# A change to a kernel

A Trainium2 kernel in raw Bass. Each change is traced through the code before it is run; then its result is given, and at the end why.

## The reference

~~~python
import numpy as np
import jax
import jax.numpy as jnp
def _softmax(x, axis=-1):
    return jax.nn.softmax(x, axis=axis)
def _gelu(x):
    return jax.nn.gelu(x, approximate=True)
def _silu(x):
    return jax.nn.silu(x)
def _sigmoid(x):
    return jax.nn.sigmoid(x)
def _layernorm(x, axis=-1, eps=1e-05):
    m = jnp.mean(x, axis=axis, keepdims=True)
    v = jnp.var(x, axis=axis, keepdims=True)
    return (x - m) / jnp.sqrt(v + eps)
def _scatter_add(tgt, idx, src, axis=0):
    return tgt.at[idx].add(src)
def _segment_sum(src, seg, n):
    return jax.ops.segment_sum(src, seg, n)
kernel_name = 'mk_rec_standalone_d1_rec_r8_4c93f6'
def setup_inputs(seed: int=0):
    np.random.seed(seed)
    _w = jnp.asarray
    def _rec_inputs():
        import jax
        import jax.numpy as jnp
        _rk = jax.random.key(seed)
        r_x = jax.random.bernoulli(jax.random.fold_in(_rk, 1), 0.0009984, (1024, 10202)).astype(jnp.float32)
        return r_x
    r_x = _rec_inputs()
    def _L0_rec_setup():
        import jax, jax.numpy as jnp
        import numpy as np
        VOCAB = 10202
        DIM = 32
        BATCH = 512
        key = jax.random.key(seed)
        k1, k2 = jax.random.split(key)
        x = (jax.random.uniform(k1, (BATCH, VOCAB), dtype=jnp.float32) < 0.001).astype(jnp.float32)
        w = jax.random.normal(k2, (VOCAB, DIM), dtype=jnp.float32) * 0.05
        b = jnp.zeros((DIM,), dtype=jnp.float32)
        return {'x': x, 'w': w, 'b': b}
    _L0_rec_all = _L0_rec_setup()
    _L0_rec_in = {k: v for k, v in _L0_rec_all.items() if k in ('w', 'b')}
    del _L0_rec_all
    return {'r_x': r_x, 'L0_rec_w': _L0_rec_in['w'], 'L0_rec_b': _L0_rec_in['b']}
def reference(r_x, L0_rec_w, L0_rec_b):
    import jax
    import jax.numpy as jnp
    def _L0_rec_ref(x, w, b):
        import jax, jax.numpy as jnp
        import numpy as np
        VOCAB = 10202
        DIM = 32
        BATCH = 512
        h = jax.nn.sigmoid(x @ w + b)
        y_pred = jax.nn.sigmoid(h @ w.T)
        return y_pred
    y = _L0_rec_ref(r_x, L0_rec_w, L0_rec_b)
    return y
_drawn_inputs = setup_inputs
def setup_inputs(seed=0):
    import zlib
    import numpy as np
    out = dict(_drawn_inputs(seed))
    spreads = {'L0_rec_b': (0.0, 2.0)}
    factors = {'r_x': 8.0}
    for name, (base, spread) in spreads.items():
        noise = np.random.default_rng([zlib.crc32(name.encode()), seed]).standard_normal(out[name].shape)
        drawn = base * np.exp(spread * noise) if base else spread * noise
        out[name] = jnp.asarray(drawn.astype(out[name].dtype))
    for name, factor in factors.items():
        out[name] = (out[name] * factor).astype(out[name].dtype)
    return out
~~~

## The kernel

This version passes the check below.

~~~python
import concourse.bass as bass
from concourse import mybir
from contextlib import ExitStack
def rec_autoencoder(nc: bass.Bass, x: bass.AP, w: bass.AP, b: bass.AP, y: bass.AP):
    f32 = mybir.dt.float32
    bf16 = mybir.dt.bfloat16
    ALU = mybir.AluOpType
    ACT = mybir.ActivationFunctionType
    ROWS, V = x.shape
    D = w.shape[1]
    P = 128
    GROUPS = P // D
    TILES = ROWS // P
    BLOCKS = -(-V // P)
    LAST = V - (BLOCKS - 1) * P
    ROUND = 4
    ROUNDS = BLOCKS // ROUND
    CHUNK_ROUNDS = 4
    CHUNK = CHUNK_ROUNDS * ROUND * P
    CHUNKS = ROUNDS // CHUNK_ROUNDS
    BANK = 512
    PAIR = 2 * BANK
    PAIRS = -(-V // PAIR)
    STACKED = 3
    BEHIND = 3
    LAG = 2
    TURNED = 4
    FILL = 8
    FILLS = BLOCKS // FILL
    assert V > (PAIRS - 1) * PAIR and BLOCKS % (ROUND * CHUNK_ROUNDS) == 0 and ROUNDS == 2 * PAIRS
    x_tiles = x.rearrange("(t p) v -> t p v", p=P)
    y_tiles = y.rearrange("(t p) v -> t p v", p=P)
    def chunk_cols(c):
        return slice(c * CHUNK, min(V, (c + 1) * CHUNK))
    def pair_cols(k):
        return slice(k * PAIR, min(V, (k + 1) * PAIR))
    ctx = ExitStack()
    with ctx:
        def sb(name, shape, dt=f32):
            return ctx.enter_context(nc.sbuf_tensor(name, shape, dt))
        def pb(name, shape):
            return ctx.enter_context(nc.psum_tensor(name, shape, f32))
        def sem(name):
            return ctx.enter_context(nc.semaphore(name))
        x_sb = sb("x_sb", [P, 2 * CHUNKS, CHUNK])
        y_sb = sb("y_sb", [P, PAIRS, PAIR])
        w_sb = sb("w_sb", [P, BLOCKS, D])
        stack_a = sb("stack_a", [P, BLOCKS * P], bf16)
        stack_b = sb("stack_b", [P, BLOCKS * P], bf16)
        turned = sb("turned", [P, TURNED, ROUND * P])
        quarters = sb("quarters", [P, P])
        h_sb = sb("h_sb", [P, 2, P])
        h_rest = sb("h_rest", [P, P])
        h_mid = sb("h_mid", [P, P], bf16)
        h_a = sb("h_a", [P, 2, P], bf16)
        h_b = sb("h_b", [P, 2, P], bf16)
        bias = sb("bias", [P, 1])
        warm = sb("warm", [1, 1])
        ident = sb("ident", [P, P])
        ident_bf = sb("ident_bf", [P, P], bf16)
        same_d = sb("same_d", [P, P])
        parts = y_sb[:, :, :].rearrange("p a b -> p (a b)").bitcast(bf16)
        part_a = parts[:, 0:BLOCKS * P].rearrange("p (c g d) -> p c g d", g=GROUPS, d=D)
        part_b = parts[:, BLOCKS * P:2 * BLOCKS * P].rearrange("p (c g d) -> p c g d", g=GROUPS, d=D)
        w_rest = stack_b[:, 0:2 * BLOCKS * D].bitcast(f32).rearrange("p (c d) -> p c d", d=D)
        turn_ps = [pb(f"turn_ps{i}", [P, BANK]) for i in range(2)]
        sum_ps = [pb(f"sum_ps{i}", [P, BANK]) for i in range(2)]
        logit_ps = [pb(f"logit_ps{i}", [P, PAIR]) for i in range(2)]
        w_loaded = sem("w_loaded")
        w_padded = sem("w_padded")
        bias_loaded = sem("bias_loaded")
        x_loaded = [sem(f"x_loaded{i}") for i in range(2 * CHUNKS)]
        consts_ready = sem("consts_ready")
        pool_step = sem("pool_step")
        part1_ready = sem("part1_ready")
        rest_ready = sem("rest_ready")
        part2_ready = sem("part2_ready")
        part3_ready = sem("part3_ready")
        part_act = sem("part_act")
        w_turned = sem("w_turned")
        w_stacked_dve = sem("w_stacked_dve")
        w_stacked_act = sem("w_stacked_act")
        round_turned = sem("round_turned")
        round_copied = sem("round_copied")
        round_summed = sem("round_summed")
        quarters_copied = sem("quarters_copied")
        sum_ready = sem("sum_ready")
        h_ready = sem("h_ready")
        h_split = sem("h_split")
        logits_ready = sem("logits_ready")
        probs_ready = sem("probs_ready")
        stored = [sem(f"stored{i}") for i in range(PAIRS)]
        def fill_bank(f):
            return logit_ps[f // 2 % 2][:, :].bitcast(bf16)[:, f % 2 * FILL * P:(f % 2 + 1) * FILL * P]
        def fill_stack(f):
            stack = stack_a if f < FILLS else stack_b
            return stack[:, f % FILLS * FILL * P:(f % FILLS + 1) * FILL * P]
        def fills_after(t, r):
            at = PAIRS * t + r // 2 - BEHIND
            return [2 * at, 2 * at + 1] if r % 2 and 0 <= at < FILLS else []
        block = ctx.enter_context(nc.Block())
        @block.sync
        def _(sp):
            def load(t, parity, c):
                cols = chunk_cols(c)
                slot = parity * CHUNKS + c
                sp.dma_start(x_sb[:, slot, 0:cols.stop - cols.start],
                             x_tiles[t, :, cols]).then_inc(x_loaded[slot], 16)
            def store(t, k):
                cols = pair_cols(k)
                sp.wait_ge(probs_ready, PAIRS * t + k + 1)
                sp.dma_start(y_tiles[t, :, cols],
                             y_sb[:, k, 0:cols.stop - cols.start]).then_inc(stored[k], 16)
            def tile_step(t, parity, loads, stores, late_stores):
                for r in range(ROUNDS):
                    if loads and r % CHUNK_ROUNDS == CHUNK_ROUNDS - 1:
                        sp.wait_ge(round_turned, ROUNDS * t + r + 1)
                        load(t + 2, parity, r // CHUNK_ROUNDS)
                    if r % 2:
                        k = r // 2
                        if k < BEHIND and late_stores:
                            store(t - 2, PAIRS - BEHIND + k)
                        if k >= BEHIND and stores:
                            store(t - 1, k - BEHIND)
            sp.wait_ge(w_padded, 1)
            sp.dma_start(w_sb[:, 0:BLOCKS - 1, :],
                         w[0:(BLOCKS - 1) * P, :].rearrange("(c p) d -> p c d", p=P)).then_inc(w_loaded, 16)
            sp.dma_start(w_sb[0:LAST, BLOCKS - 1, :], w[(BLOCKS - 1) * P:V, :]).then_inc(w_loaded, 16)
            for c in range(CHUNKS):
                load(0, 0, c)
            for g in range(GROUPS):
                sp.dma_start(bias[g * D:(g + 1) * D, 0:1], b.rearrange("(d o) -> d o", o=1)).then_inc(bias_loaded, 16)
            for c in range(CHUNKS):
                load(1, 1, c)
            tile_step(0, 0, True, False, False)
            tile_step(1, 1, True, True, False)
            with sp.Fori(0, (TILES - 4) // 2) as i:
                for e in range(2):
                    tile_step(2 * i + 2 + e, e, True, True, True)
            for t in range(TILES - 2, TILES):
                tile_step(t, t % 2, False, True, True)
            for k in range(BEHIND):
                store(TILES - 2, PAIRS - BEHIND + k)
            for k in range(PAIRS):
                store(TILES - 1, k)
            for k in range(PAIRS):
                sp.wait_ge(stored[k], 16 * TILES)
        @block.gpsimd
        def _(pool):
            steps = [0]
            def step(ins):
                steps[0] += 1
                ins.then_inc(pool_step, 1)
                pool.wait_ge(pool_step, steps[0])
            nc.gpsimd.memset(w_sb[:, BLOCKS - 1, :], 0.0).then_inc(w_padded, 1)
            step(nc.gpsimd.memset(ident[:, :], 0.0))
            step(nc.gpsimd.affine_select(out=ident[:, :], in_=ident[:, :], compare_op=ALU.not_equal, fill=1.0,
                                         base=0, pattern=[[-1, P]], channel_multiplier=1))
            nc.gpsimd.tensor_copy(ident_bf[:, :], ident[:, :])
            step(nc.gpsimd.memset(same_d[:, :], 0.0))
            for g in range(GROUPS):
                v = same_d[:, :].rearrange("p (g d) -> p g d", d=D)
                ins = nc.gpsimd.affine_select(out=v, in_=v, compare_op=ALU.not_equal, fill=1.0,
                                              base=-g * D, pattern=[[0, GROUPS], [-1, D]], channel_multiplier=1)
                if g < GROUPS - 1:
                    step(ins)
            ins.then_inc(consts_ready, 1)
            pool.wait_ge(part2_ready, 1)
            nc.gpsimd.tensor_tensor(part_b[:, :, 0, :], w_rest, part_a[:, :, 1, :], ALU.subtract).then_inc(part3_ready, 1)
            def split_h(t, parity, n, reuse):
                c = [0]
                def then(ins):
                    c[0] += 1
                    ins.then_inc(pool_step, 1)
                    pool.wait_ge(pool_step, n + c[0])
                a, bb, h = h_a[:, parity, :], h_b[:, parity, :], h_sb[:, parity, :]
                pool.wait_ge(h_ready, t + 1)
                if reuse:
                    pool.wait_ge(logits_ready, PAIRS * (t - 1))
                then(nc.gpsimd.tensor_copy(a, h))
                then(nc.gpsimd.tensor_tensor(h_rest[:, :], h, a, ALU.subtract))
                then(nc.gpsimd.tensor_copy(h_mid[:, :], h_rest[:, :]))
                then(nc.gpsimd.tensor_tensor(bb, h_rest[:, :], h_mid[:, :], ALU.subtract))
                nc.gpsimd.tensor_copy(bb[0:D], a[0:D]).then_inc(h_split, 1)
                nc.gpsimd.tensor_copy(bb[2 * D:3 * D], h_mid[2 * D:3 * D, :]).then_inc(h_split, 1)
                nc.gpsimd.tensor_copy(a[2 * D:4 * D], h_mid[2 * D:4 * D, :]).then_inc(h_split, 1)
            STEPS = 4
            base = steps[0]
            for t in range(TILES):
                split_h(t, t % 2, base + STEPS * t, t >= 2)
        @block.scalar
        def _(act):
            def decode(t, k, first):
                cols = pair_cols(k)
                n = cols.stop - cols.start
                act.wait_ge(logits_ready, PAIRS * t + k + 1)
                if not first:
                    act.wait_ge(stored[k], 16 * t)
                nc.scalar.activation(y_sb[:, k, 0:n], logit_ps[k % 2][:, 0:n],
                                     ACT.Sigmoid).then_inc(probs_ready, 1)
            def encode(t, parity, reuse):
                act.wait_ge(sum_ready, t + 1)
                if reuse:
                    act.wait_ge(h_split, STACKED * (t - 1))
                nc.scalar.activation(h_sb[:, parity, :], sum_ps[parity][:, 0:P], ACT.Sigmoid,
                                     bias=bias[:, 0:1]).then_inc(h_ready, 1)
            def fill(f):
                act.wait_ge(w_turned, f + 1)
                nc.scalar.copy(fill_stack(f), fill_bank(f)).then_inc(w_stacked_act, 1)
            def tile_step(t, parity, decodes, late_decodes):
                for k in range(PAIRS):
                    if k == 1:
                        encode(t - 1, parity, late_decodes)
                    if k < BEHIND and late_decodes:
                        decode(t - 2, PAIRS - BEHIND + k, False)
                    if k >= BEHIND and decodes:
                        decode(t - 1, k - BEHIND, not late_decodes)
            act.wait_ge(consts_ready, 1)
            nc.scalar.activation(warm[0:1, 0:1], ident[0:1, 0:1], ACT.Sigmoid)
            act.wait_ge(w_loaded, 32)
            nc.scalar.copy(part_a[:, :, 2, :], w_sb[:, :, :]).then_inc(part_act, 1)
            nc.scalar.copy(part_b[:, :, 1, :], w_sb[:, :, :]).then_inc(part_act, 1)
            act.wait_ge(rest_ready, 1)
            nc.scalar.copy(part_a[:, :, 3, :], w_rest).then_inc(part_act, 1)
            nc.scalar.copy(part_b[:, :, 3, :], w_rest).then_inc(part_act, 1)
            act.wait_ge(part3_ready, 1)
            nc.scalar.copy(part_b[:, :, 2, :], part_b[:, :, 0, :]).then_inc(part_act, 1)
            for f in range(1, 2 * FILLS, 2):
                fill(f)
            act.wait_ge(bias_loaded, 16 * GROUPS)
            for k in range(PAIRS):
                if k == 1:
                    encode(0, 0, False)
                if k >= BEHIND:
                    decode(0, k - BEHIND, True)
            for k in range(PAIRS):
                if k == 1:
                    encode(1, 1, False)
                if k < BEHIND:
                    decode(0, PAIRS - BEHIND + k, True)
                else:
                    decode(1, k - BEHIND, False)
            with act.Fori(0, (TILES - 4) // 2) as i:
                for e in range(2):
                    tile_step(2 * i + 3 + e, e, True, True)
            for t in (TILES - 1,):
                tile_step(t, (t - 1) % 2, True, True)
            decode(TILES - 2, PAIRS - BEHIND, False)
            encode(TILES - 1, (TILES - 1) % 2, True)
            for k in range(PAIRS - BEHIND + 1, PAIRS):
                decode(TILES - 2, k, False)
            for k in range(PAIRS):
                decode(TILES - 1, k, False)
        @block.vector
        def _(dve):
            def copy_round(t, r, first):
                slot = r % TURNED
                dve.wait_ge(round_turned, ROUNDS * t + r + 1)
                if not (first and r < TURNED):
                    dve.wait_ge(round_summed, ROUNDS * t + r + 1 - TURNED)
                if r < ROUNDS - 1:
                    nc.vector.tensor_copy(turned[:, slot, :], turn_ps[r % 2][:, :]).then_inc(round_copied, 1)
                else:
                    full = (ROUND - 1) * P
                    nc.vector.tensor_copy(turned[:, slot, 0:full], turn_ps[r % 2][:, 0:full])
                    nc.vector.tensor_copy(turned[0:LAST, slot, full:], turn_ps[r % 2][0:LAST, full:]).then_inc(round_copied, 1)
            def copy_quarters(t, parity, first):
                dve.wait_ge(round_summed, ROUNDS * (t + 1))
                if not first:
                    dve.wait_ge(sum_ready, t)
                nc.vector.tensor_copy(quarters[:, :], sum_ps[parity][:, 0:P]).then_inc(quarters_copied, 1)
            def tile_step(t, parity, first):
                for r in range(ROUNDS):
                    copy_round(t, r, False)
                    if r == LAG - 1:
                        copy_quarters(t - 1, 1 - parity, first)
            def fill(f):
                dve.wait_ge(w_turned, f + 1)
                nc.vector.tensor_copy(fill_stack(f), fill_bank(f)).then_inc(w_stacked_dve, 1)
            dve.wait_ge(w_loaded, 32)
            nc.vector.tensor_copy(part_a[:, :, 0, :], w_sb[:, :, :]).then_inc(part1_ready, 1)
            dve.wait_ge(part1_ready, 1)
            nc.vector.tensor_tensor(w_rest, w_sb[:, :, :], part_a[:, :, 0, :], ALU.subtract).then_inc(rest_ready, 1)
            for r in range(ROUNDS):
                copy_round(0, r, True)
                if r == 1:
                    dve.wait_ge(rest_ready, 1)
                    nc.vector.tensor_copy(part_a[:, :, 1, :], w_rest).then_inc(part2_ready, 1)
                for f in fills_after(0, r)[0:1]:
                    fill(f)
            for r in range(ROUNDS):
                copy_round(1, r, False)
                if r == LAG - 1:
                    copy_quarters(0, 0, True)
                for f in fills_after(1, r)[0:1]:
                    fill(f)
            with dve.Fori(0, (TILES - 2) // 2) as i:
                for e in range(2):
                    tile_step(2 * i + 2 + e, e, False)
            copy_quarters(TILES - 1, (TILES - 1) % 2, False)
        @block.tensor
        def _(pe):
            def turn(t, parity, r):
                bank = turn_ps[r % 2]
                slot = parity * CHUNKS + r // CHUNK_ROUNDS
                for j in range(ROUND):
                    at = (r % CHUNK_ROUNDS * ROUND + j) * P
                    n = P if (r, j) != (ROUNDS - 1, ROUND - 1) else LAST
                    ins = nc.tensor.transpose(bank[0:n, j * P:(j + 1) * P], x_sb[:, slot, at:at + n], ident[:, :])
                ins.then_inc(round_turned, 1)
            def add_round(parity, r):
                for j in range(ROUND):
                    n = P if (r, j) != (ROUNDS - 1, ROUND - 1) else LAST
                    ins = nc.tensor.matmul(sum_ps[parity][j * D:(j + 1) * D, 0:P], w_sb[0:n, ROUND * r + j, :],
                                           turned[0:n, r % TURNED, j * P:(j + 1) * P],
                                           start=(r == 0), stop=(r == ROUNDS - 1))
                ins.then_inc(round_summed, 1)
            def add_quarters(t, parity):
                pe.wait_ge(quarters_copied, t + 1)
                nc.tensor.matmul(sum_ps[parity][:, 0:P], same_d[:, :], quarters[:, :],
                                 start=True, stop=True).then_inc(sum_ready, 1)
            def decode(t, parity, k, free):
                if k == 0:
                    pe.wait_ge(h_split, STACKED * (t + 1))
                if free:
                    pe.wait_ge(probs_ready, PAIRS * t + k - 1)
                cols = pair_cols(k)
                for at in range(cols.start, cols.stop, BANK):
                    n = min(BANK, cols.stop - at)
                    out = logit_ps[k % 2][:, at - cols.start:at - cols.start + n]
                    nc.tensor.matmul(out, h_a[:, parity, :], stack_a[:, at:at + n], start=True, stop=False)
                    ins = nc.tensor.matmul(out, h_b[:, parity, :], stack_b[:, at:at + n], start=False, stop=True)
                ins.then_inc(logits_ready, 1)
            def fill(f):
                if f == 0:
                    pe.wait_ge(part_act, 3)
                    pe.wait_ge(part2_ready, 1)
                if f == FILLS:
                    pe.wait_ge(part_act, 5)
                    pe.wait_ge(part3_ready, 1)
                if f >= 4:
                    pe.wait_ge(w_stacked_act if f % 2 else w_stacked_dve, f // 2 - 1)
                part = part_a if f < FILLS else part_b
                for j in range(FILL):
                    lhs = part[:, f % FILLS * FILL + j, :, :].rearrange("p g d -> p (g d)")
                    ins = nc.tensor.transpose(fill_bank(f)[:, j * P:(j + 1) * P], lhs, ident_bf[:, :])
                ins.then_inc(w_turned, 1)
            def round_step(t, parity, use, r, started, reuse):
                if r % CHUNK_ROUNDS == 0:
                    pe.wait_ge(x_loaded[parity * CHUNKS + r // CHUNK_ROUNDS], 16 * use)
                if started or r >= LAG:
                    pe.wait_ge(round_copied, ROUNDS * t + r + 1 - LAG)
                turn(t, parity, r)
                if r >= LAG:
                    if r == LAG and reuse:
                        pe.wait_ge(h_ready, t - 1)
                    add_round(parity, r - LAG)
                elif started:
                    add_round(1 - parity, ROUNDS - LAG + r)
                if r == LAG + 1 and started:
                    add_quarters(t - 1, 1 - parity)
            pe.wait_ge(consts_ready, 1)
            for r in range(ROUNDS):
                if r == LAG:
                    pe.wait_ge(w_loaded, 32)
                round_step(0, 0, 1, r, False, False)
                for f in fills_after(0, r):
                    fill(f)
            for r in range(ROUNDS):
                round_step(1, 1, 1, r, True, False)
                for f in fills_after(1, r):
                    fill(f)
                if r % 2 and r // 2 >= BEHIND:
                    if r // 2 == BEHIND:
                        pe.wait_ge(w_stacked_dve, FILLS)
                        pe.wait_ge(w_stacked_act, FILLS)
                    decode(0, 0, r // 2 - BEHIND, r // 2 - BEHIND >= 2)
            with pe.Fori(0, (TILES - 2) // 2) as i:
                for e in range(2):
                    t = 2 * i + 2 + e
                    for r in range(ROUNDS):
                        round_step(t, e, i + 2, r, True, True)
                        if r % 2 and r // 2 < BEHIND:
                            decode(t - 2, e, PAIRS - BEHIND + r // 2, True)
                        if r % 2 and r // 2 >= BEHIND:
                            decode(t - 1, 1 - e, r // 2 - BEHIND, True)
            last = (TILES - 1) % 2
            pe.wait_ge(round_copied, ROUNDS * TILES)
            for r in range(ROUNDS - LAG, ROUNDS):
                add_round(last, r)
            decode(TILES - 2, 1 - last, PAIRS - BEHIND, True)
            add_quarters(TILES - 1, last)
            for k in range(PAIRS - BEHIND + 1, PAIRS):
                decode(TILES - 2, 1 - last, k, True)
            for k in range(PAIRS):
                decode(TILES - 1, last, k, True)
_INS = ['r_x', 'L0_rec_w', 'L0_rec_b']
def kernel(**inputs):
    import numpy as _np
    import concourse.bacc as _bacc
    from concourse import mybir as _mybir
    from concourse.bass_utils import run_bass_kernel_spmd as _run
    nc = _bacc.Bacc("TRN2", target_bir_lowering=False, num_devices=1)
    arrays, args = {}, []
    for name in _INS:
        a = _np.ascontiguousarray(inputs[name])
        arrays[f"in_{name}_dram"] = a
        args.append(nc.dram_tensor(f"in_{name}_dram", a.shape, _mybir.dt.from_np(a.dtype), kind="ExternalInput").ap())
    shape = inputs['r_x'].shape
    args.append(nc.dram_tensor("out_0_dram", shape, _mybir.dt.float32, kind="ExternalOutput").ap())
    rec_autoencoder(nc, *args)
    r = _run(nc, [arrays], core_ids=[0])
    return r.results[0]["out_0_dram"]
~~~

## The check

Each version is built for the chip and then run in the instruction-level simulator with its race detector on. The run must end, and the outputs must be finite and agree with the reference within bounds. A version can fail by a data race, a semaphore race, a deadlock, NaN or inf, wrong values, a read of memory that it has not written, or a refusal by the build. The simulator fills memory that was never written with NaN and refuses most reads of bytes that still belong to an earlier tile.

## Change 1, to the kernel above

~~~diff
--- before.py
+++ after.py
@@ -43,7 +43,7 @@
         def sem(name):
             return ctx.enter_context(nc.semaphore(name))
         x_sb = sb("x_sb", [P, 2 * CHUNKS, CHUNK])
-        y_sb = sb("y_sb", [P, PAIRS, PAIR])
+        y_sb = sb("y_sb", [P, CHUNKS, CHUNK])
         w_sb = sb("w_sb", [P, BLOCKS, D])
         stack_a = sb("stack_a", [P, BLOCKS * P], bf16)
         stack_b = sb("stack_b", [P, BLOCKS * P], bf16)
@@ -89,7 +89,7 @@
         h_split = sem("h_split")
         logits_ready = sem("logits_ready")
         probs_ready = sem("probs_ready")
-        stored = [sem(f"stored{i}") for i in range(PAIRS)]
+        stored = [sem(f"stored{i}") for i in range(CHUNKS)]
         def fill_bank(f):
             return logit_ps[f // 2 % 2][:, :].bitcast(bf16)[:, f % 2 * FILL * P:(f % 2 + 1) * FILL * P]
         def fill_stack(f):
@@ -107,10 +107,11 @@
                 sp.dma_start(x_sb[:, slot, 0:cols.stop - cols.start],
                              x_tiles[t, :, cols]).then_inc(x_loaded[slot], 16)
             def store(t, k):
-                cols = pair_cols(k)
-                sp.wait_ge(probs_ready, PAIRS * t + k + 1)
-                sp.dma_start(y_tiles[t, :, cols],
-                             y_sb[:, k, 0:cols.stop - cols.start]).then_inc(stored[k], 16)
+                if k % 2:
+                    cols = chunk_cols(k // 2)
+                    sp.wait_ge(probs_ready, PAIRS * t + k + 1)
+                    sp.dma_start(y_tiles[t, :, cols],
+                                 y_sb[:, k // 2, 0:cols.stop - cols.start]).then_inc(stored[k // 2], 16)
             def tile_step(t, parity, loads, stores, late_stores):
                 for r in range(ROUNDS):
                     if loads and r % CHUNK_ROUNDS == CHUNK_ROUNDS - 1:
@@ -122,16 +123,9 @@
                             store(t - 2, PAIRS - BEHIND + k)
                         if k >= BEHIND and stores:
                             store(t - 1, k - BEHIND)
-            sp.wait_ge(w_padded, 1)
-            sp.dma_start(w_sb[:, 0:BLOCKS - 1, :],
-                         w[0:(BLOCKS - 1) * P, :].rearrange("(c p) d -> p c d", p=P)).then_inc(w_loaded, 16)
-            sp.dma_start(w_sb[0:LAST, BLOCKS - 1, :], w[(BLOCKS - 1) * P:V, :]).then_inc(w_loaded, 16)
-            for c in range(CHUNKS):
-                load(0, 0, c)
-            for g in range(GROUPS):
-                sp.dma_start(bias[g * D:(g + 1) * D, 0:1], b.rearrange("(d o) -> d o", o=1)).then_inc(bias_loaded, 16)
-            for c in range(CHUNKS):
-                load(1, 1, c)
+            for t in range(2):
+                for c in range(CHUNKS):
+                    load(t, t, c)
             tile_step(0, 0, True, False, False)
             tile_step(1, 1, True, True, False)
             with sp.Fori(0, (TILES - 4) // 2) as i:
@@ -143,8 +137,8 @@
                 store(TILES - 2, PAIRS - BEHIND + k)
             for k in range(PAIRS):
                 store(TILES - 1, k)
-            for k in range(PAIRS):
-                sp.wait_ge(stored[k], 16 * TILES)
+            for c in range(CHUNKS):
+                sp.wait_ge(stored[c], 16 * TILES)
         @block.gpsimd
         def _(pool):
             steps = [0]
@@ -194,9 +188,10 @@
                 cols = pair_cols(k)
                 n = cols.stop - cols.start
                 act.wait_ge(logits_ready, PAIRS * t + k + 1)
-                if not first:
-                    act.wait_ge(stored[k], 16 * t)
-                nc.scalar.activation(y_sb[:, k, 0:n], logit_ps[k % 2][:, 0:n],
+                if not first and k % 2 == 0:
+                    act.wait_ge(stored[k // 2], 16 * t)
+                at = k % 2 * PAIR
+                nc.scalar.activation(y_sb[:, k // 2, at:at + n], logit_ps[k % 2][:, 0:n],
                                      ACT.Sigmoid).then_inc(probs_ready, 1)
             def encode(t, parity, reuse):
                 act.wait_ge(sum_ready, t + 1)
@@ -215,6 +210,12 @@
                         decode(t - 2, PAIRS - BEHIND + k, False)
                     if k >= BEHIND and decodes:
                         decode(t - 1, k - BEHIND, not late_decodes)
+            act.dma_start(w_sb[:, 0:BLOCKS - 1, :],
+                          w[0:(BLOCKS - 1) * P, :].rearrange("(c p) d -> p c d", p=P)).then_inc(w_loaded, 16)
+            act.wait_ge(w_padded, 1)
+            act.dma_start(w_sb[0:LAST, BLOCKS - 1, :], w[(BLOCKS - 1) * P:V, :]).then_inc(w_loaded, 16)
+            for g in range(GROUPS):
+                act.dma_start(bias[g * D:(g + 1) * D, 0:1], b.rearrange("(d o) -> d o", o=1)).then_inc(bias_loaded, 16)
             act.wait_ge(consts_ready, 1)
             nc.scalar.activation(warm[0:1, 0:1], ident[0:1, 0:1], ACT.Sigmoid)
             act.wait_ge(w_loaded, 32)
@@ -277,14 +278,15 @@
             def fill(f):
                 dve.wait_ge(w_turned, f + 1)
                 nc.vector.tensor_copy(fill_stack(f), fill_bank(f)).then_inc(w_stacked_dve, 1)
-            dve.wait_ge(w_loaded, 32)
-            nc.vector.tensor_copy(part_a[:, :, 0, :], w_sb[:, :, :]).then_inc(part1_ready, 1)
-            dve.wait_ge(part1_ready, 1)
-            nc.vector.tensor_tensor(w_rest, w_sb[:, :, :], part_a[:, :, 0, :], ALU.subtract).then_inc(rest_ready, 1)
             for r in range(ROUNDS):
                 copy_round(0, r, True)
-                if r == 1:
-                    dve.wait_ge(rest_ready, 1)
+                if r == LAG - 1:
+                    dve.wait_ge(w_loaded, 32)
+                    nc.vector.tensor_copy(part_a[:, :, 0, :], w_sb[:, :, :]).then_inc(part1_ready, 1)
+                    dve.wait_ge(part1_ready, 1)
+                    nc.vector.tensor_tensor(w_rest, w_sb[:, :, :], part_a[:, :, 0, :],
+                                            ALU.subtract).then_inc(rest_ready, 1)
+                if r == 2 * LAG - 1:
                     nc.vector.tensor_copy(part_a[:, :, 1, :], w_rest).then_inc(part2_ready, 1)
                 for f in fills_after(0, r)[0:1]:
                     fill(f)
~~~

### Trace

1. The diff, hunk by hunk.
 - `y_sb` becomes `[P, CHUNKS, CHUNK]`. `parts`, `part_a` and `part_b` are views of it.
 - `stored` has `CHUNKS` semaphores.
 - `store` acts only for odd `k` and moves one chunk.
 - The `w` and `bias` loads and the `w_padded` wait leave the SP queue. SP now starts with ten `load`s.
 - The final SP waits run over chunks.
 - ACT `decode` writes into half a chunk and waits on `stored[k // 2]` only for even `k`.
 - ACT now issues the `w` and `bias` DMAs.
 - DVE makes `part_a[:, :, 0, :]` and `w_rest` after round 1 of tile 0, and copies `w_rest` to `part_a[:, :, 1, :]` after round 3. The line `dve.wait_ge(rest_ready, 1)` is gone.

2. Constants. V = 10202, TILES = 8, BLOCKS = 80, LAST = 90, ROUNDS = 20, CHUNK = 2048, CHUNKS = 5, PAIRS = 10, FILLS = 10. `y_sb` was 10 x 1024 fp32 and is 5 x 2048 fp32, so its size does not change. The view `"p a b -> p (a b)"` gives the same 10240 words, so both part views keep their bytes.

3. Output indices. `decode(t, 0)` writes chunk 0, columns 0:1024, and `decode(t, 1)` writes chunk 0, columns 1024:2048. `decode(t, 9)` has columns 9216:10202, n = 986, and writes chunk 4, 1024:2010. `store(t, 9)` uses `chunk_cols(4)` = 8192:10202, 2010 columns, all written by k = 8 and k = 9. Its wait is probs_ready >= 10t + 10. The last middle store, k = 7, takes chunk 3 at 10t + 8. No unwritten column is stored.

4. Can the odd decode overwrite a chunk that is still being stored? `decode(t, 2c)` waits for `stored[c]` >= 16t, which needs the whole store of tile t-1, and `decode(t, 2c+1)` follows on ACT's FIFO. For t = 1, c = 0 the value is 16; for t = 7 it is 112. Only one store of a chunk is in flight at a time, because tile t's store needs decodes that waited for tile t-1's. The full multiple of 16 means that the data has landed. The SP tail waits for 128 = 16 x 8. This closes.

5. Can the later stores cause a cycle? `decode(t-1, 6)` on ACT needs `store(t-2, 7)`, which SP issues in its tile t step at r = 1, ahead of that step's loads. The PE issues the matching decode at r = 19 of tile t. `decode(t-1, 8)` is issued by the PE in tile t+1 at r = 3 and needs `store(t-2, 9)`, at r = 5 of SP's step t. SP's only earlier block there is the load at r = 3, which waits for a turn the PE reaches without that decode. `decode(t-1, 0)` needs `store(t-2, 1)`, at r = 9 of SP's step t-1. No cycle appears.

6. The ACT loads. A plain DMA from ACT is legal HWDGE. The first writes `w_sb[:, 0:79, :]`, while the Pool memset writes block 79, so the missing wait before it does no harm. The second writes rows 0:90 of block 79 after `act.wait_ge(w_padded, 1)`. Rows 90:128 stay zero. Each adds 16 to `w_loaded`, and ACT, DVE and PE all wait for the total of 32, which also orders them after the memset. `bias_loaded` reaches 64 as `16 * GROUPS` asks. SP's loads use one semaphore per slot, so their earlier place on the queue is harmless.

7. DVE start. Rounds 0 and 1 need only x and the identity: PE turns 0 and 1 have no `round_copied` wait. At r = 1 DVE waits for `w_loaded`, writes `part_a[:, :, 0, :]`, waits for `part1_ready`, then writes `w_rest` by `tensor_tensor(...).then_inc(rest_ready, 1)`. PE fill 0 comes at r = 7, because `at` = 7 // 2 - 3 = 0, and waits for `part_act` >= 3 and `part2_ready`. DVE supplies both by r = 3 without needing that fill. No deadlock here.

8. What orders the read of `w_rest` at r = 3 after its write at r = 1? Both are DVE instructions. Between them stand `copy_round(0, 2)` and `copy_round(0, 3)`. They wait for `round_turned` >= 3 and >= 4. Neither waits on `round_summed`, since `first and r < TURNED` holds. DVE has no wait on `rest_ready` left.

9. Does `round_turned` >= 4 carry the order indirectly? It is the PE's turn 3, issued after `pe.wait_ge(round_copied, ROUNDS * t + r + 1 - LAG)` = 0 + 3 + 1 - 2 = 2. The second increment of `round_copied` is by `copy_round(0, 1)`, which DVE issues before the `w_rest` subtraction. For turn 2 the value is 1. So turn 3 can be finished while the subtraction's completion has been seen by nobody on this path. The first wait that would carry it is turn 4, `round_copied` >= 3, met by `copy_round(0, 2)`, issued after the subtraction; it belongs to `copy_round(0, 4)`, one round after the read.

10. Does another chain reach DVE by r = 3? ACT waits for `rest_ready` and raises `part_act`, but only PE `fill` reads that, first at r = 7. PE at r = 2 and 3 also waits for `w_loaded`, a DMA semaphore unrelated to the subtraction. DVE's first `fill` wait on `w_turned` is at r = 7. No chain exists.

11. Is the DVE queue's own order enough? The Trainium skill on the Vector engine says that the DRAIN does not make a same-engine read-after-write safe, and that the compiler also treats such a pair as needing a semaphore. It also reports that one intervening DVE op removed the stale read on the chip; here two copies intervene. That measurement makes stale values unlikely, but it is not a semaphore order, and a detector that goes by waits has none to use. The kernel itself waits on `part1_ready` between two DVE instructions for the same kind of pair, and the earlier version waited on `rest_ready` although copies 0 and 1 stood between.

12. Remaining places. Pool reads `w_rest` after `part2_ready`, which comes from the DVE copy after the subtraction, so this hangs on the same unordered pair. ACT's reads of `w_rest` keep their `rest_ready` wait. Later DVE fills into `stack_b` are behind PE waits on `part_act` >= 5 and `part3_ready`.

13. The output regrouping and the moved loads close. One fault stands: `part_a[:, :, 1, :]` is copied from `w_rest` at r = 3 with no wait covering the write, one round too early for the rotation to cover it. The values would probably come out right, so the expected failure is the race report, before any output is compared. The uncertainty is whether in-order DVE issue with two copies between is accepted. The forecast is a data race on `w_rest`.

Verdict before the run: it fails with a data race (chance of passing: 24 in 100).

### Result

The version failed with a data race.

~~~text
RaceCondition: Single-core race (core 0)
READ(stack_b) without proper synchronization with prior op WRITE(stack_b) which is DVE instruction #4, but this READ is only synchronized with DVE instructions through #3.
Prior Instruction I-732 : DVE TensorTensor wait:S[part1_ready]>=1 out=[dt.float32@stack_b_set:[[5120, 128], [1, 2560]]] in=[dt.float32@w_sb_set:[[2560, 128], [1, 2560]], dt.bfloat16@y_sb_set:[[20480, 128], [128, 80], [1, 32]]] op=AluOpType.subtract  update:S[rest_ready]++1
Current Instruction I-737 : DVE TensorCopy out=[dt.bfloat16@y_sb_set+32:[[20480, 128], [128, 80], [1, 32]]] in=[dt.float32@stack_b_set:[[5120, 128], [1, 2560]]]  update:S[part2_ready]++1
~~~

## Trying a fix

Step 8 found it: the message's `stack_b` is `w_rest`, I-732 the subtraction raising `rest_ready`, and I-737 the copy raising `part2_ready`, synchronized only through DVE instruction #3 when #4 is needed. The dropped `rest_ready` wait must return before that copy; its new place can stay.

~~~diff
--- before.py
+++ after.py
@@ -288,4 +288,5 @@
                                             ALU.subtract).then_inc(rest_ready, 1)
                 if r == 2 * LAG - 1:
+                    dve.wait_ge(rest_ready, 1)
                     nc.vector.tensor_copy(part_a[:, :, 1, :], w_rest).then_inc(part2_ready, 1)
                 for f in fills_after(0, r)[0:1]:
~~~

The restored wait covers the subtraction's completion, so the copy reads a finished `w_rest`, and the Pool read behind `part2_ready` is ordered as well. The only increment of `rest_ready` is issued at r = 1 of the same queue, so the wait cannot block and no count or space changes. The remaining risk is a fault that the early race hid in the halved stores or the ACT loads; their counts of 128, 32 and 64 close. Chance of passing: 91 in 100.

The patched version passed the check.

The pass confirms that the restored wait cures the fault in the check; the patched version was not run on a chip. It adds only the order the read lacks, keeps the moved preparation, regrouped stores and ACT loads, and gives up only the freedom to start the copy before the subtraction completes. The wait could also stand directly after the subtraction, at the cost of holding `copy_round(0, 2)` and `copy_round(0, 3)` behind it.

## Why change 1 failed

The deciding rule is in the Trainium skill on the Vector engine: queue order alone does not make a same-engine read-after-write safe. Before the change, `dve.wait_ge(rest_ready, 1)` ordered this pair.

That page measured one intervening DVE op as enough to remove the stale read, and two copies stand here. Stale data on a chip is therefore unlikely, but that measurement used other operand pairs and is no guarantee.

The trace in hindsight. Steps 8 to 10 decided it: no wait before the read covers the subtraction.

Step 5 is false in "SP's only earlier block there is the load at r = 3": `store(t - 2, 7)` at r = 1 also waits, on `probs_ready` >= 10(t - 2) + 8.

Step 7 is false in "DVE supplies both by r = 3": DVE supplies `part2_ready`, while ACT increments `part_act`, the third time only after DVE's `rest_ready`.

Step 10 is false in "PE at r = 2 and 3 also waits for `w_loaded`": the line `if r == LAG:` places that wait at r = 2 alone.

Step 12 is false in "so this hangs on the same unordered pair". `part2_ready` is incremented by a DVE instruction that follows the subtraction, and in the check a wait for it covers the earlier DVE writes too. The passing kernel relies on this: in a tile's last round the first copy into `turned` has no increment, and the PE reads it behind the second copy's `round_copied`. Pool's own read of `w_rest` was therefore ordered before the patch as well. What Pool takes from `part_a[:, :, 1, :]` still depends on the unordered read.

None of these slips touches the finding. The patched version keeps the regrouped stores and the moved loads, and its pass settles those doubts for the check.

To carry over. When a DVE instruction reads what an earlier DVE instruction wrote, and the semaphores are placed by hand, find a wait or an explicit drain before the reader that covers the writer's completion, directly or through other engines. In the check, other intervening instructions on the same queue do not count as either.
